# A change to a kernel

A Trainium2 kernel in raw Bass for eight cores. Each change is traced through the code before it is run; then its result is given, and at the end why.

## The inputs

From the reference program:

~~~python
kernel_name = 'mk_vit_tower_d1_tok_img256_r4_15c676'
~~~

The reference program's inputs, by name, type and shape, before any split over the cores:

~~~text
x: float32 [32, 64, 64, 64]
L0_tok_ln_q_w: float32 [64]
L0_tok_ln_q_b: float32 [64]
L0_tok_Wq: float32 [64, 64]
L0_tok_ln_kv_w: float32 [64]
L0_tok_ln_kv_b: float32 [64]
L0_tok_Wkv: float32 [128, 64]
L0_tok_proj_w: float32 [64, 64]
L0_tok_proj_b: float32 [64]
L0_attn_f_in_proj_w: float32 [256, 64]
L0_attn_f_in_proj_b: float32 [256]
L0_attn_f_x_proj_w: float32 [384, 128]
L0_attn_f_x_proj_b: float32 [384]
L0_attn_f_dt_bias: float32 [128]
L0_attn_f_A_log: float32 [128, 16]
L0_attn_f_D_skip: float32 [128]
L0_attn_f_out_proj_w: float32 [64, 128]
L0_attn_f_out_proj_b: float32 [64]
L0_attn_b_in_proj_w: float32 [256, 64]
L0_attn_b_in_proj_b: float32 [256]
L0_attn_b_x_proj_w: float32 [384, 128]
L0_attn_b_x_proj_b: float32 [384]
L0_attn_b_dt_bias: float32 [128]
L0_attn_b_A_log: float32 [128, 16]
L0_attn_b_D_skip: float32 [128]
L0_attn_b_out_proj_w: float32 [64, 128]
L0_attn_b_out_proj_b: float32 [64]
L0_attn_norm_w: float32 [64]
L0_attn_norm_b: float32 [64]
L0_attn_conv_w: float32 [64, 1, 3]
L0_attn_conv_b: float32 [64]
L0_ffn_gate_w: float32 [64, 16]
L0_ffn_gate_b: float32 [16]
L0_ffn_w1: float32 [16, 64, 128]
L0_ffn_w2: float32 [16, 64, 128]
L0_ffn_w3: float32 [16, 128, 64]
~~~

## The kernel

This version passes the check below. Parts that the changes do not touch are left out, as marked.

~~~python
from contextlib import contextmanager
import concourse.bass as bass
from concourse import mybir
F32 = mybir.dt.float32
F16 = mybir.dt.float16
BF16 = mybir.dt.bfloat16
ALU = mybir.AluOpType
ACT = mybir.ActivationFunctionType
AX = mybir.AxisListType
CORES = 8
BATCH, C, SIDE, STRIDE, HEADS = 32 // CORES, 64, 64, 4, 8
T = (SIDE // STRIDE) ** 2
N = STRIDE * STRIDE
PIX = N * T
HALVES = 2
STEPS = BATCH // HALVES
COLS = STEPS * T
DI, SN = 128, 16
SP = DI // HEADS
EXPERTS, HID = 16, 128
EPS = 1e-5
BANK = 512
CH = 2 * BANK
KCH = PIX // CH
RUNS = [("f", 0), ("f", 1), ("b", 0), ("b", 1)]
WIDE = HALVES * T
LANDINGS, DECAYS, STATES, HIDDENS = 8, 8, 16, 4
PAIRS = N // 2
PIECES = [(k, 2) for k in range(0, N - 2, 2)] + [(N - 2, 1), (N - 1, 1)]
PICKS = HALVES * T // 128
# ... lines 31 to 34 left out
    {"skip": 1, "out": 0, "centre": 1, "variance": 1, "gate": 2, "turn": 6},
]
ACT_AT = [
# ... lines 38 to 44 stand in the diff
    {"gated": 0, "scale": 1},
    {"gated": 0, "scale": 1},
    {"gated": 0, "add": 1, "scale": 2, "logits": 3, "second": 4, "tokens": 4, "weights": 5, "parts": 5},
]
POOL_AT = [
    {"dt": 2, "rest": 3, "low": 4},
# ... lines 51 to 55 left out
ACT_LAST = {"square": 3, "root": 6, "tokens": 8, "ratio": 12, "dispatch": 15}
DVE_LAST = {"gated": 1, "add": 3, "scale": 7, "logits": 9, "second": 10, "tokens": 12, "weights": 13, "parts": 14}
TQ = T // 4
PARTS = [("mean", 128), ("sum_c", 32), ("sum_d", 32), ("center", 128), ("ysel", 128), ("dup", 1),
# ... lines 60 to 70 left out
PACKED = _n
EARLY = AT["f_win"][0]
class Core:
    def __init__(self, nc):
        self.nc = nc
        self.sems = {}
        self.weights_in = nc.alloc_semaphore("weights_in")
        self.out_written = nc.alloc_semaphore("out_written")
        self.pack = nc.alloc_sbuf_tensor("pack", [128, PACKED], F32)
        self.bsel = nc.alloc_sbuf_tensor("bsel", [128, 4 * 128], F16)
# ... lines 81 to 83 left out
        self.wk = nc.alloc_sbuf_tensor("wk_folded", [128, 128], F32)
        self.wv = nc.alloc_sbuf_tensor("wv_folded", [128, 128], F32)
        self.cols = nc.alloc_sbuf_tensor("cols", [128, 16], F32)
        self.neg_a = nc.alloc_sbuf_tensor("neg_a", [128, 2 * SP], F32)
# ... lines 88 to 90 left out
        self.w_raw = nc.alloc_sbuf_tensor("w_raw", [128, 2 * EXPERTS * HID], F32)
# ... lines 92 to 97 left out
    def p(self, name, i=0, w=None):
        at, width = AT[name]
        return self.pack[:, at + i:at + i + (width if w is None else w)]
# ... lines 101 to 111 left out
    def take(self, words, dtype=F32):
        at, self.used = self.used, self.used + words
        assert self.used <= self.arena_words, self.used
        view = self.arena[:, at:at + words]
        return view if dtype == F32 else view.bitcast(dtype)
    def bank(self, b, n=1):
        return self.psum[:, b * BANK:(b + n) * BANK]
def attention_and_tower(core, xin, params, bsel, rsel, psel, weights, out):
    nc, p, S = core.nc, core.p, core.sem
    xt = [core.take(PIX) for _ in range(STEPS)]
    scaled = core.take(3 * 128)
    xsq = core.take(PIX)
    kq = core.take(PIX)
    mean_t = core.take(8 * T)
    v = [core.take(PIX) for _ in range(STEPS)]
# ... lines 127 to 133 stand in the diff
    top, den, rden = (core.take(TQ) for _ in range(3))
    slot = [core.bank(0, 2), core.bank(2, 2)]
# ... lines 136 to 142 stand in the diff
    q_bias, o_bias = core.cols[:, 0:1], core.cols[:, 2:3]
    def bcast_n(view, n):
# ... lines 145 to 158 stand in the diff
        @block.sync
        def _(sp):
# ... lines 161 to 168 stand in the diff
            sp.dma_start(core.rsel[:, :], rsel).then_inc(S("late_params_in"), 16)
            sp.dma_start(core.psel[:, :], psel).then_inc(S("late_params_in"), 16)
            for kept, source in zip((core.w_raw, core.sel, core.w3), weights):
                sp.dma_start(kept[:, :], source).then_inc(core.weights_in, 16)
            tower_sync(sp, core, t, tower_sem, out)
        @block.gpsimd
        def _(pool):
            def mean(s, par):
                for c in range(KCH):
                    pool.wait_ge(S(f"x_in{s}_{c}"), 16)
                pool.wait_ge(S("rf_sum"), s)
                x = xt[par]
                pool.tensor_tensor(mean_t, x[:, 0:8 * T], x[:, 8 * T:16 * T], ALU.add).then_inc(S("mean_part"), 1)
                for i, n in enumerate((4, 2)):
                    pool.wait_ge(S("mean_part"), 3 * s + i - 2)
                    pool.tensor_tensor(mean_t[:, 0:n * T], mean_t[:, 0:n * T], mean_t[:, n * T:2 * n * T], ALU.add)\
                        .then_inc(S("mean_part"), 1)
                pool.wait_ge(S("mean_part"), 3 * s)
# ... lines 187 to 207 stand in the diff
            def pre_x(s, c):
                if s > 0 and c == 0:
                    act.wait_ge(S("sum_x2"), s)
                act.wait_ge(S(f"x_in{s}_{c}"), 16)
                act.activation(xsq[:, chunk(c)], xt[s][:, chunk(c)], ACT.Square).then_inc(S("x_sq"), 1)
            def pre_rf(s):
                act.wait_ge(S("rf_sum"), s + 1)
                act.activation(rf_sq, rf, ACT.Square, scale=1.0 / N).then_inc(S("rf_sq"), 1)
            def base(s):
                act.wait_ge(S("bias_o"), 1)
                act.activation(core.h[:, bass.ds(s * T, T)], rf, ACT.Identity, bias=o_bias, scale=1.0 / N)\
                   .then_inc(S("h_base"), 1)
            def pre_q_square(s):
                act.wait_ge(S("q_stats"), s + 1)
                act.activation(q_musq, small[:, 0:T], ACT.Square, scale=1.0 / N).then_inc(S("q_musq"), 1)
            def pre_q_rstd(s):
                act.wait_ge(S("q_var"), s + 1)
                act.activation(q_rstd, q_rstd, ACT.Ln, bias=EPS).then_inc(S("q_ln"), 1)
                act.wait_ge(S("q_ln"), s + 1)
                act.activation(q_rstd, q_rstd, ACT.Exp, scale=-0.5).then_inc(S("q_rstd"), 1)
            def pre_x_square(s):
                act.wait_ge(S("sum_x"), s + 1)
                if s > 0:
                    act.wait_ge(S("x_var"), s)
                act.activation(musq, rows, ACT.Square).then_inc(S("x_musq"), 1)
            def pre_x_rstd(s, par):
                act.wait_ge(S("x_var"), s + 1)
# ... lines 235 to 290 stand in the diff
                dve.wait_ge(S("x_in0_0"), 16)
                for c in range(1, KCH):
                    dve.wait_ge(S(f"x_in0_{c}"), 16)
                    if c > 1:
                        dve.wait_ge(S("mean_first"), c - 1)
                    dve.tensor_tensor(mean_t[:, 0:CH], xt[0][:, chunk(0)] if c == 1 else mean_t[:, 0:CH],
                                      xt[0][:, chunk(c)], ALU.add).then_inc(S("mean_first"), 1)
                dve.wait_ge(S("mean_first"), KCH - 1)
# ... lines 299 to 305 left out
                dve.tensor_scalar(scaled[:, 128:256], p("wk"), p("lnkv_w"), None, ALU.mult)
                dve.tensor_scalar(scaled[:, 256:384], p("wv"), p("lnkv_w"), None, ALU.mult).then_inc(S("fold_scaled"), 1)
# ... lines 308 to 313 left out
                dve.tensor_scalar(core.cols[:, 0:1], fold_cols[:, 0:1], C ** -0.5, None, ALU.mult).then_inc(S("folded"), 1)
            def fold_out_bias():
                dve.wait_ge(S("bias_o_mm"), 1)
                dve.tensor_tensor(core.cols[:, 2:3], fold_cols[:, 2:3], p("proj_b"), ALU.add).then_inc(S("bias_o"), 1)
            def fold_late():
# ... lines 319 to 326 left out
                dve.tensor_scalar(p("b_win"), p("b_win"), p("norm_w"), None, ALU.mult)
                dve.wait_ge(S("a_exp"), 1)
                dve.tensor_scalar(core.neg_a[:, :], core.neg_a[:, :], -1.0, None, ALU.mult).then_inc(S("folded"), 1)
            def pre_q_var(s):
                dve.wait_ge(S("q_musq"), s + 1)
                dve.tensor_tensor(q_rstd, small[:, T:2 * T], q_musq, ALU.subtract).then_inc(S("q_var"), 1)
# ... lines 333 to 342 stand in the diff
                dve.tensor_tensor(rstd[par], rows, musq, ALU.subtract).then_inc(S("x_var"), 1)
            def weigh_k(s, c):
                dve.wait_ge(S("k_mm"), KCH * s + c + 1)
                if c == 0:
                    dve.wait_ge(S("q_out"), s + 1)
# ... lines 348 to 366 stand in the diff
                if i == 3 and s > 0:
                    dve.wait_ge(S("o_mm"), s)
                dve.tensor_tensor(av_sum if i == 3 else w[:, 0:n], w[:, 0:n], w[:, n:2 * n], ALU.add)\
                   .then_inc(S("av_sum" if i == 3 else "av_part"), 1)
            def halve_last(s, w):
                dve.wait_ge(S("av"), KCH * (s + 1))
                late = by_n(w)[:, :, T // 2:T]
                dve.tensor_tensor(late[:, 0:8], late[:, 0:8], late[:, 8:16], ALU.add).then_inc(S("av_part"), 1)
                dve.wait_ge(S("av_half"), 2)
            def finish(s):
                dve.wait_ge(S("o_mm"), s + 1)
# ... lines 378 to 446 stand in the diff
            def quarters(weights, source):
                for half in range(2):
                    for g in range(4):
                        view = by_n(source)[:, half * 8:half * 8 + 8, g * TQ:(g + 1) * TQ]
                        mm = pe.matmul(rows[32 * g:32 * g + 32, half * BANK:(half + 1) * BANK], weights, view,
                                       start=True, stop=True)
                return mm
            def fold():
# ... lines 455 to 458 left out
                pe.matmul(fold_cols[:, 0:1], p("wq"), p("lnq_b"), start=True, stop=True)
                pe.matmul(fold_cols[:, 1:2], p("wv"), p("lnkv_b"), start=True, stop=True).then_inc(S("fold_mm"), 1)
            def fold_out_bias():
                pe.wait_ge(S("folded"), 1)
# ... lines 463 to 469 stand in the diff
                    mm = pe.matmul(late_folds[:, C + i:C + i + 1], p("b_win", at, 128), p("norm_b"), start=True, stop=True)
                mm.then_inc(S("late_fold_mm"), 1)
            def pre_q(s):
# ... lines 473 to 485 stand in the diff
                    pe.wait_ge(S("s_scaled"), s)
                quarters(p("sum_c"), xt[par]).then_inc(S("sum_x"), 1)
            def pre_sum_squares(s):
                pe.wait_ge(S("x_sq"), KCH * (s + 1))
                pe.wait_ge(S("x_musq"), s + 1)
                quarters(p("sum_c"), xsq).then_inc(S("sum_x2"), 1)
            def project(weights, source, dst):
                for b in range(2):
# ... lines 494 to 584 stand in the diff
        take = core.take
        self.w_high, self.w_low = (take(EXPERTS * HID, F16) for _ in range(2))
        self.square = [take(T) for _ in range(2)]
        self.rstd = [take(T) for _ in range(2)]
        self.xi, self.zs, self.bm, self.cm = ([take(WIDE)] for _ in range(4))
        self.soft, self.dt, self.dx, self.rest = (take(WIDE) for _ in range(4))
        self.parts = [take(WIDE // 2, BF16) for _ in range(3)]
        self.rows = [take(4 * WIDE // 2, BF16)]
        self.landing = take(LANDINGS * WIDE)
        self.decay = take(DECAYS * WIDE)
# ... lines 595 to 601 left out
        self.tokens = [take(WIDE // 2, F16) for _ in range(2)]
        self.first, self.second = (take(PICKS * EXPERTS) for _ in range(2))
        self.top, self.pick, self.second_top, self.gap = (take(PICKS) for _ in range(4))
        self.dispatch_parts = take(PICKS * EXPERTS, F16)
        self.dispatch = [take(T // 2, F16) for _ in range(2)]
# ... lines 607 to 618 left out
    def norm_banks(self, i):
        if i in (0, 1, 5):
            bank = {0: self.y_bank[0], 1: self.high_bank, 5: self.y_bank[1]}[i]
# ... lines 622 to 625 left out
    def route_banks(self, j):
        bank = self.y_bank[j]
        return bank[:, 0:PICKS * EXPERTS], bank.bitcast(F16)[0:4 * EXPERTS, BANK:BANK + T]
    def route_tiles(self, j):
        w = PICKS * EXPERTS
        bank = self.y_bank[j]
        score, key, sent = (bank[:, w * i:w * (i + 1)] for i in (1, 2, 3))
        top, weight, ratio = (bank[:, 3 * T // 2 + PICKS * i:3 * T // 2 + PICKS * (i + 1)] for i in range(3))
# ... lines 634 to 637 left out
    at = n * WIDE % view.shape[-1]
# ... lines 639 to 641 left out
def tower_tensor(pe, core, t, S):
# ... lines 643 to 660 left out
        at, bank = {"xi": (0, t.low_bank), "z": (256, t.z_bank[r])}[name]
# ... lines 662 to 664 left out
    def project_xi(r, name):
        d, _ = RUNS[r]
        i, bank, freed = {"dtp": (0, t.low_bank, "xi"), "b": (1, t.b_bank[r], "z" if r else "xi"), "c": (2, t.low_bank, "dt_relu")}[name]
        pe.wait_ge(S(freed), r + 1)
        pe.matmul(bank, p(d + "_wx", 128 * i, 128), t.xi[r % 2], start=True, stop=True).then_inc(S(f"{name}_mm"), 1)
# ... lines 670 to 687 left out
    def skip(r):
        d, _ = RUNS[r]
# ... lines 690 to 719 left out
    def turn_dispatch(j):
        pe.wait_ge(S("dispatch_parts"), 2 * j + 2)
        for i in range(T // 128):
            mm = pe.transpose(t.route_banks(j)[1][:, 128 * i:128 * i + 128], t.dispatch_parts[:, 64 * i:64 * i + 64],
                              core.sel[:, 2 * EXPERTS * 128:])
        mm.then_inc(S("turned"), 1)
    def expert_in(j, e):
        n = EXPERTS * j + e
# ... lines 728 to 734 stand in the diff
            if n == 0 and which == 1:
                pe.wait_ge(S("scan"), SP * 4)
            if n >= 2:
                pe.wait_ge(S(used), n - 1)
            pe.matmul(bank[n % 2], t.w_high[:, at:at + HID], t.tokens[j], start=True, stop=False)
            pe.matmul(bank[n % 2], t.w_low[:, at:at + HID], t.tokens[j], start=False, stop=True).then_inc(S(name), 1)
        if e == 0:
            pe.wait_ge(S("dispatch"), j + 1)
# ... lines 743 to 756 left out
    def first(k):
        if k == 0:
            centre(0)
        if k == 1:
            variance(0)
        if k == 2:
# ... lines 763 to 772 stand in the diff
        project_in(1, "z")
        for r in range(4):
            at = PE_AT[r]
# ... lines 776 to 827 left out
def tower_chain(engine, t, S):
    def add_dt(r):
        engine.wait_ge(S("dt_ln"), r + 1)
        engine.wait_ge(S("dt_relu"), r + 1)
        engine.tensor_tensor(t.dt, t.dt, t.soft, ALU.add).then_inc(S("dt"), 1)
    def times_xi(r):
        engine.wait_ge(S("dt"), r + 1)
        engine.wait_ge(S("xi"), r + 1)
        if r >= 1:
            engine.wait_ge(S("dx_part"), 3 * r)
        engine.tensor_tensor(t.dx, t.dt, t.xi[r % 2], ALU.mult).then_inc(S("dx"), 1)
    def part_rest(r):
        engine.wait_ge(S("dx_part"), 3 * r + 1)
        engine.tensor_tensor(t.rest, t.dx, t.parts[0], ALU.subtract).then_inc(S("dx_rest"), 1)
    def part_low(r):
        engine.wait_ge(S("dx_part"), 3 * r + 2)
        engine.tensor_tensor(t.parts[2], t.rest, t.parts[1], ALU.subtract).then_inc(S("dx_part"), 1)
    return add_dt, times_xi, part_rest, part_low
def tower_scalar(act, core, t, S):
    p, x = core.p, core.x[:, :]
    def square(i):
        act.wait_ge(S("centred"), i + 1)
        if i >= 2:
            act.wait_ge(S("variance"), i - 1)
        bias = core.cols[:, 5:6] if i in (2, 3) else 0.0
        act.activation(t.square[i % 2], t.norm_banks(i)[0], ACT.Square, bias=bias).then_inc(S("squares"), 1)
    def inverse_root(i):
        act.wait_ge(S("variance"), i + 1)
        if i >= 2:
            act.wait_ge(S("x_ready"), i - 1)
        act.activation(t.rstd[i % 2], t.norm_banks(i)[1], ACT.Ln, bias=EPS).then_inc(S("rstd_ln"), 1)
        act.wait_ge(S("rstd_ln"), i + 1)
        act.activation(t.rstd[i % 2], t.rstd[i % 2], ACT.Exp, scale=-0.5).then_inc(S("rstd"), 1)
    def silu_xi(r):
        d, _ = RUNS[r]
# ... lines 863 to 869 left out
        d, _ = RUNS[r]
# ... lines 871 to 880 left out
        act.activation(t.soft, t.low_bank, ACT.Abs, bias=b_dt).then_inc(S("dt_abs"), 1)
# ... lines 882 to 884 left out
        act.activation(t.dt, t.low_bank, ACT.Relu, bias=b_dt).then_inc(S("dt_relu"), 1)
        act.wait_ge(S("dt_abs"), r + 1)
        act.activation(t.soft, t.soft, ACT.Exp, scale=-1.0).then_inc(S("dt_exp"), 1)
        act.wait_ge(S("dt_exp"), r + 1)
        act.activation(t.soft, t.soft, ACT.Ln, bias=1.0).then_inc(S("dt_ln"), 1)
    def plain(r, name, out, bank):
        d, _ = RUNS[r]
# ... lines 892 to 894 left out
        act.activation(out, bank, ACT.Identity, bias=p(f"{d}_b{name.upper()}")).then_inc(S(f"{name}_out"), 1)
    def part_high(r):
        act.wait_ge(S("dx"), r + 1)
        if r >= 1:
            act.wait_ge(S("dx_rows"), 48 * r)
            act.wait_ge(S("dx_mm"), SP * (r - 1) + 4)
        act.activation(t.parts[0], t.dx, ACT.Copy).then_inc(S("dx_part"), 1)
# ... lines 902 to 904 left out
    def decay(r, i):
        for k in (2 * i, 2 * i + 1):
# ... lines 907 to 914 left out
            act.activation(by_seq(wide(t.decay, n, 1))[:, :, 1:T], by_seq(wide(t.landing, n, 1))[:, :, 1:T], ACT.Exp,
                           scale=core.neg_a[:, at:at + 1]).then_inc(S("decay"), 1)
    def gelu():
        act.preload_act_table_set("gelu_and_others")
        act.wait_ge(S("conv"), 3)
        act.activation(t.conv, t.conv, ACT.Gelu, bias=p("conv_b")).then_inc(S("conv_gelu"), 1)
        act.preload_act_table_set("natural_log_exp_and_others")
    def tokens_high(j):
# ... lines 923 to 929 left out
    def ratio_exp(j):
        act.wait_ge(S("gap"), j + 1)
        act.activation(t.gap, t.gap, ACT.Exp).then_inc(S("ratio"), 1)
    def dispatch_out(j):
        act.wait_ge(S("turned"), j + 1)
        act.activation(t.dispatch[j][0:64, :], t.route_banks(j)[1], ACT.Copy).then_inc(S("dispatch"), 1)
    def silu_hidden(n):
        act.wait_ge(S("h1_mm"), n + 1)
        if n >= 2:
# ... lines 939 to 1002 stand in the diff
        n = SP * r + k
        pool.wait_ge(S("scan"), n + w)
        if k == 0:
            pool.wait_ge(S("c_out"), r + 1)
        part = wide(t.state, n, w).rearrange("p (k c) -> p k c", c=WIDE)
# ... lines 1008 to 1014 stand in the diff
        pool.tensor_tensor(core.h[:, :], core.h[:, :], t.conv, ALU.add).then_inc(S("conv_added"), 1)
    pool.wait_ge(core.sem("h_out"), 1)
    pool.memset(by_seq(t.decay)[:, :, 0:1], 0.0).then_inc(S("starts"), 1)
    for r in range(4):
        at = POOL_AT[r]
# ... lines 1020 to 1032 left out
def tower_vector(dve, core, t, S):
    add_dt, times_xi, part_rest, part_low = tower_chain(dve, t, S)
    p, x, h = core.p, core.x[:, :], core.h[:, :]
    def scale(i):
        dve.wait_ge(S("rstd"), i + 1)
        j = i % 2
        out, bias = half(x, j), 0.0
        if i in (2, 3):
            out, bias = half(x, j)[:, ::-1], core.cols[:, 5:6]
# ... lines 1042 to 1068 left out
        after, before = by_seq(t.conv)[:, :, 1:T], by_seq(t.conv)[:, :, 0:T - 1]
# ... lines 1070 to 1114 left out
    def pick_first(j):
        score, _, _, top, _, _ = t.route_tiles(j)
        pick_top(j, t.top, t.first)
        mark(dve.tensor_reduce(top, rows(score), AX.X, ALU.max))
    def pick_second(j):
        score, _, _, top, _, _ = t.route_tiles(j)
# ... lines 1121 to 1125 left out
    def weigh(j):
        _, _, sent, _, weight, ratio = t.route_tiles(j)
# ... lines 1128 to 1136 left out
    def split_dispatch(j):
# ... lines 1138 to 1144 left out
        parts = t.dispatch_parts.rearrange("p (t k u) -> p k t u", k=2, u=HALVES * EXPERTS)
# ... lines 1146 to 1148 left out
    def gate_hidden(n):
# ... lines 1150 to 1153 left out
        dve.tensor_tensor(t.hidden[n % HIDDENS], t.h2_bank[n % 2], t.act_h[n % 2], ALU.mult).then_inc(S("h12"), 1)
    def weigh_hidden(n):
        dve.wait_ge(S("d_mm"), n + 1)
        dve.wait_ge(S("h12"), n + 1)
        dve.tensor_tensor(t.hidden[n % HIDDENS], t.d_bank[n % 2], t.hidden[n % HIDDENS], ALU.mult).then_inc(S("hidden"), 1)
# ... lines 1159 to 1171 stand in the diff
            at = DVE_AT[r]
            for k in range(PAIRS):
                inject(r, k)
# ... lines 1175 to 1256 left out
    core = Core(nc)
# ... lines 1258 to 1274 left out
    mean = (same_half / 64).astype(f32)
# ... lines 1276 to 1278 left out
    sum_d = (i[:, None] // 8 == r[None] % 16).astype(f32)
    ysel = np.concatenate([(8 * j + i[:, None] % 8 == r[None]) for j in range(4)], 1).astype(f32)
    dup = -((i % 32) // 16).astype(f32).reshape(-1, 1)
    bsel = np.concatenate([(i[:, None] // 32 == g) & (i[:, None] % 16 == i[None] // 8) for g in range(4)], 1)
# ... lines 1283 to 1307 left out
        top, bottom = (lambda w: np.concatenate([w, zero])), (lambda w: np.concatenate([zero, w]))
        xp, xb = a["x_proj_w"], a["x_proj_b"]
        rows = np.concatenate([xd(xp[:DI]), nh(xp[DI:2 * DI]), nh(xp[2 * DI:])])
# ... lines 1311 to 1322 left out
    params = np.concatenate([pieces[name] for name, _ in PARTS], 1).astype(f32)
# ... lines 1324 to 1341 left out
~~~

## The check

Each version is built for the chip and then run in the instruction-level simulator with its race detector on. The run must end, and the outputs must be finite and agree with the reference within bounds. A version can fail by a data race, a semaphore race, a deadlock, NaN or inf, wrong values, a read of memory that it has not written, or a refusal by the build. The simulator fills memory that was never written with NaN and refuses most reads of bytes that still belong to an earlier tile.

## Change 1, to the kernel above

~~~diff
--- before.py
+++ after.py
@@ -38,7 +38,7 @@
     {"silu": 2, "softplus": 3, "parts": 5},
     {"square": 3, "root": 3, "silu": 3, "softplus": 4, "parts": 6},
     {"square": 3, "root": 3, "silu": 3, "softplus": 4, "parts": 6},
-    {"square": 4, "root": 4},
+    {"high_weights": (0, 1, 2, 3), "square": 4, "root": 4},
 ]
 DVE_AT = [
     {},
@@ -127,7 +127,7 @@
     rf, rf_sq, q_musq, q_rstd, q, av_sum = (core.take(T) for _ in range(6))
     musq = core.take(CH)
     rstd = [core.take(CH) for _ in range(2)]
-    prob = core.take(CH)
+    prob = [core.take(CH) for _ in range(STEPS)]
     gain = core.take(CH)
     hi = core.take(CH // 2, F16)
     prob16 = core.take(CH // 2, F16)
@@ -136,7 +136,7 @@
     rows = core.bank(4, 2)
     small = core.bank(6)
     qb = core.bank(7)
-    folds, fold_cols, late_folds = core.bank(2), core.bank(3), qb[:, T:]
+    folds, fold_cols, late_folds = core.bank(4), core.bank(5), qb[:, T:]
     core.used = 0
     t = Tower(core)
     tower_sem = lambda name: core.sem("tower_" + name)
@@ -145,14 +145,16 @@
         return view.unsqueeze(1).to_broadcast([128, n, view.shape[-1]])
     def by_n(view):
         return view.rearrange("p (n t) -> p n t", n=N)
-    def schedule(step):
-        for s in range(STEPS):
-            step(s, s % 2, front=True, back=s > 0, pre=s + 1 < STEPS)
-        step(STEPS, 0, front=False, back=True, pre=False)
-    def prob_slot(s, c):
-        return slot[(c + 1) % 2 if s == STEPS - 1 else 1]
-    def v_slot(s, c):
-        return slot[c % 2 if s == 0 else 0]
+    def uses(kind, s, *chunks):
+        return [(kind, s, c) for c in chunks]
+    slot_uses = (uses("v", 0, 0, 1, 2) + uses("k", 0, 0, 1, 2, 3) + uses("v", 0, 3) + uses("k", 1, 0, 1, 2, 3)
+                 + [use for c in range(KCH) for use in (("p", 0, c), ("v", 1, c))] + uses("p", 1, 0, 1, 2, 3))
+    slot_freed = {"v": "v_out", "k": "kq", "p": "av"}
+    def slot_of(kind, s, c):
+        return slot[slot_uses.index((kind, s, c)) % 2]
+    def slot_before(kind, s, c):
+        at = slot_uses.index((kind, s, c)) - 2
+        return None if at < 0 else (S(slot_freed[slot_uses[at][0]]), KCH * slot_uses[at][1] + slot_uses[at][2] + 1)
     def chunk(c):
         return slice(c * CH, (c + 1) * CH)
     with nc.Block() as block:
@@ -161,8 +163,8 @@
             def load_pixels(s):
                 for c in range(KCH):
                     sp.dma_start(xt[s][:, chunk(c)], xin[s][:, chunk(c)]).then_inc(S(f"x_in{s}_{c}"), 16)
+            sp.dma_start(core.pack[:, 0:EARLY], params[:, 0:EARLY]).then_inc(S("params_in"), 16)
             load_pixels(0)
-            sp.dma_start(core.pack[:, 0:EARLY], params[:, 0:EARLY]).then_inc(S("params_in"), 16)
             load_pixels(1)
             sp.dma_start(core.pack[:, EARLY:], params[:, EARLY:]).then_inc(S("late_params_in"), 16)
             sp.dma_start(core.bsel[:, :], bsel).then_inc(S("late_params_in"), 16)
@@ -187,21 +189,21 @@
                 pool.wait_ge(S("q_mm"), s)
                 pool.wait_ge(S("h_base"), s)
                 pool.tensor_tensor(rf, mean_t[:, 0:T], mean_t[:, T:2 * T], ALU.add).then_inc(S("rf_sum"), 1)
-            def step(s, par, front, back, pre):
-                if pre:
-                    mean(s + 1, 1 - par)
-                if front:
-                    pool.wait_ge(S("s_exp"), s + 1)
-                    pool.tensor_tensor(gain, prob, rstd[par], ALU.mult).then_inc(S("gain"), 1)
-                    pool.wait_ge(S("gain"), s + 1)
-                    pool.wait_ge(S("inv_den"), s + 1)
-                    pool.tensor_tensor(by_n(prob), by_n(gain), bcast_n(rden, N), ALU.mult).then_inc(S("prob"), 1)
-                if s == STEPS:
-                    for c in range(2):
-                        pool.wait_ge(S("av"), KCH * (s - 1) + c + 1)
-                        early = by_n(v[1 - par])[:, :, c * TQ:(c + 1) * TQ]
-                        pool.tensor_tensor(early[:, 0:8], early[:, 0:8], early[:, 8:16], ALU.add).then_inc(S("av_half"), 1)
-            schedule(step)
+            def weigh_prob(s):
+                pool.wait_ge(S("s_exp"), s + 1)
+                pool.tensor_tensor(gain, prob[s], rstd[s], ALU.mult).then_inc(S("gain"), 1)
+                pool.wait_ge(S("gain"), s + 1)
+                pool.wait_ge(S("inv_den"), s + 1)
+                pool.tensor_tensor(by_n(prob[s]), by_n(gain), bcast_n(rden, N), ALU.mult).then_inc(S("prob"), 1)
+            def halve_early(s, c):
+                pool.wait_ge(S("av"), KCH * s + c + 1)
+                early = by_n(v[s])[:, :, c * TQ:(c + 1) * TQ]
+                pool.tensor_tensor(early[:, 0:8], early[:, 0:8], early[:, 8:16], ALU.add).then_inc(S("av_half"), 1)
+            mean(1, 1)
+            weigh_prob(0)
+            weigh_prob(1)
+            halve_early(1, 0)
+            halve_early(1, 1)
             tower_gpsimd(pool, core, t, tower_sem)
         @block.scalar
         def _(act):
@@ -235,56 +237,63 @@
                 act.activation(rstd[par], rstd[par], ACT.Ln, bias=EPS).then_inc(S("x_ln"), 1)
                 act.wait_ge(S("x_ln"), s + 1)
                 act.activation(rstd[par], rstd[par], ACT.Exp, scale=-0.5).then_inc(S("x_rstd"), 1)
-            def v_out(s, par, c):
+            def v_out(s, c):
                 act.wait_ge(S("v_mm"), KCH * s + c + 1)
-                act.activation(v[par][:, c * CH:(c + 1) * CH], v_slot(s, c), ACT.Copy).then_inc(S("v_out"), 1)
-            def step(s, par, front, back, pre):
-                if front:
-                    v_out(s, par, 0)
-                if pre:
-                    pre_x(s + 1, 0)
-                if front:
-                    v_out(s, par, 1)
-                if pre:
-                    pre_rf(s + 1)
-                    pre_x(s + 1, 1)
-                if front:
-                    v_out(s, par, 2)
-                if pre:
-                    base(s + 1)
-                    pre_x(s + 1, 2)
-                if front and s == 0:
-                    v_out(s, par, 3)
-                if front:
-                    act.wait_ge(S("s_centred"), s + 1)
-                    act.activation(prob, prob, ACT.Exp).then_inc(S("s_exp"), 1)
-                if pre:
-                    pre_x(s + 1, 3)
-                    pre_q_square(s + 1)
-                    pre_q_rstd(s + 1)
-                if pre:
-                    pre_x_square(s + 1)
-                if front and s > 0:
-                    v_out(s, par, 3)
-                if front:
-                    act.wait_ge(S("prob"), s + 1)
-                    act.activation(hi, prob, ACT.Copy).then_inc(S("prob_hi"), 1)
-                if pre:
-                    pre_x_rstd(s + 1, 1 - par)
+                act.activation(v[s][:, c * CH:(c + 1) * CH], slot_of("v", s, c), ACT.Copy).then_inc(S("v_out"), 1)
+            def exp(s):
+                act.wait_ge(S("s_centred"), s + 1)
+                act.activation(prob[s], prob[s], ACT.Exp).then_inc(S("s_exp"), 1)
+            def prob_high(s):
+                act.wait_ge(S("prob"), s + 1)
+                if s > 0:
+                    act.wait_ge(S("prob16"), s)
+                act.activation(hi, prob[s], ACT.Copy).then_inc(S("prob_hi"), 1)
+            def bias_q(s):
+                act.wait_ge(S("q_scaled"), s + 1)
+                act.wait_ge(S("folded"), 1)
+                if s > 0:
+                    act.wait_ge(S("kq"), KCH * s)
+                act.activation(q, qb[:, 0:T], ACT.Identity, bias=q_bias).then_inc(S("q_out"), 1)
+            tower_first, tower_rest = tower_scalar(act, core, t, tower_sem)
             act.preload_act_table_set("natural_log_exp_and_others")
-            for c in range(KCH):
-                pre_x(0, c)
+            pre_x(0, 0)
+            pre_x(0, 1)
+            pre_x(0, 2)
+            v_out(0, 0)
+            pre_x(0, 3)
+            v_out(0, 1)
             pre_rf(0)
+            v_out(0, 2)
             pre_q_square(0)
             pre_q_rstd(0)
+            bias_q(0)
             pre_x_square(0)
-            pre_x_rstd(0, 0)
             base(0)
             act.wait_ge(S("late_params_in"), 64)
             act.activation(core.neg_a[:, 0:SP], p("f_alog"), ACT.Exp)
             act.activation(core.neg_a[:, SP:2 * SP], p("b_alog"), ACT.Exp).then_inc(S("a_exp"), 1)
-            schedule(step)
-            tower_scalar(act, core, t, tower_sem)
+            pre_x_rstd(0, 0)
+            pre_x(1, 0)
+            pre_rf(1)
+            base(1)
+            pre_x(1, 1)
+            v_out(0, 3)
+            pre_q_square(1)
+            pre_q_rstd(1)
+            bias_q(1)
+            pre_x(1, 2)
+            pre_x(1, 3)
+            exp(0)
+            pre_x_square(1)
+            prob_high(0)
+            pre_x_rstd(1, 1)
+            exp(1)
+            for c in range(KCH):
+                v_out(1, c)
+            tower_first(0)
+            prob_high(1)
+            tower_first(1)
+            tower_rest()
         @block.vector
         def _(dve):
             def mean_first():
@@ -333,10 +342,7 @@
             def pre_q(s):
                 dve.wait_ge(S("q_rstd"), s + 1)
                 dve.wait_ge(S("q_mm"), s + 1)
-                dve.tensor_tensor(q, qb[:, 0:T], q_rstd, ALU.mult).then_inc(S("q_scaled"), 1)
-                dve.wait_ge(S("q_scaled"), s + 1)
-                dve.wait_ge(S("folded"), 1)
-                dve.tensor_scalar(q, q, q_bias, None, ALU.add).then_inc(S("q_out"), 1)
+                dve.tensor_tensor(qb[:, 0:T], qb[:, 0:T], q_rstd, ALU.mult).then_inc(S("q_scaled"), 1)
             def pre_x(s, par):
                 dve.wait_ge(S("sum_x2"), s + 1)
                 dve.wait_ge(S("x_musq"), s + 1)
@@ -348,19 +354,19 @@
                     if s > 0:
                         dve.wait_ge(S("scores"), s)
                 dve.tensor_tensor(kq[:, c * CH:(c + 1) * CH].rearrange("p (n t) -> p n t", t=T),
-                                  slot[c % 2].rearrange("p (n t) -> p n t", t=T), bcast_n(q, CH // T), ALU.mult)\
+                                  slot_of("k", s, c).rearrange("p (n t) -> p n t", t=T), bcast_n(q, CH // T), ALU.mult)\
                    .then_inc(S("kq"), 1)
             def split_prob(s):
                 dve.wait_ge(S("prob_hi"), s + 1)
                 if s > 0:
                     dve.wait_ge(S("a_mm"), KCH * s)
-                dve.scalar_tensor_tensor(prob16, hi, p("dup"), prob, ALU.mult, ALU.add).then_inc(S("prob16"), 1)
-            def weigh_v(s, par, c):
+                dve.scalar_tensor_tensor(prob16, hi, p("dup"), prob[s], ALU.mult, ALU.add).then_inc(S("prob16"), 1)
+            def weigh_v(s, c):
                 dve.wait_ge(S("a_mm"), KCH * s + c + 1)
                 if c == 0:
                     dve.wait_ge(S("v_out"), KCH * (s + 1))
-                quarter = by_n(v[par])[:, :, c * TQ:(c + 1) * TQ]
-                dve.tensor_tensor(quarter, by_n(prob_slot(s, c)), quarter, ALU.mult).then_inc(S("av"), 1)
+                quarter = by_n(v[s])[:, :, c * TQ:(c + 1) * TQ]
+                dve.tensor_tensor(quarter, by_n(slot_of("p", s, c)), quarter, ALU.mult).then_inc(S("av"), 1)
             def halve_v(s, w, i):
                 dve.wait_ge(*((S("av"), KCH * (s + 1)) if i == 0 else (S("av_part"), 3 * s + i)))
                 n = 8 * T >> i
@@ -378,69 +384,64 @@
                 dve.wait_ge(S("h_base"), s + 1)
                 cols = core.h[:, bass.ds(s * T, T)]
                 dve.tensor_tensor(cols, qb[:, T:2 * T], cols, ALU.add).then_inc(S("h_out"), 1)
-            def step(s, par, front, back, pre):
-                if front:
-                    weigh_k(s, 0)
-                    weigh_k(s, 1)
-                    pre_x(s, par)
-                if s == STEPS:
-                    for i in range(1, 4):
-                        halve_v(s - 2, v[par], i)
-                if front:
-                    weigh_k(s, 2)
-                    weigh_k(s, 3)
-                if front and s > 0:
-                    fold_late()
-                if back:
-                    split_prob(s - 1)
-                if back:
-                    weigh_v(s - 1, 1 - par, 0)
-                if s == STEPS:
-                    finish(s - 2)
-                if front:
-                    dve.wait_ge(S("scores"), s + 1)
-                    dve.wait_ge(S("x_rstd"), s + 1)
-                    if back:
-                        dve.wait_ge(S("prob16"), s)
-                    dve.tensor_tensor(prob, rows, rstd[par], ALU.mult).then_inc(S("s_scaled"), 1)
-                    dve.wait_ge(S("s_scaled"), s + 1)
-                    dve.tensor_reduce(top, prob.rearrange("p (n t) -> p t n", n=N), AX.X, ALU.max)\
-                       .then_inc(S("s_max"), 1)
-                    dve.wait_ge(S("s_max"), s + 1)
-                    dve.tensor_tensor(by_n(prob), by_n(prob), bcast_n(top, N), ALU.subtract)\
-                       .then_inc(S("s_centred"), 1)
-                if back:
-                    weigh_v(s - 1, 1 - par, 1)
-                if back:
-                    weigh_v(s - 1, 1 - par, 2)
-                if pre:
-                    pre_q_var(s + 1)
-                if front:
-                    dve.wait_ge(S("s_exp"), s + 1)
-                    dve.tensor_reduce(den, prob.rearrange("p (n t) -> p t n", n=N), AX.X, ALU.add)\
-                       .then_inc(S("s_den"), 1)
-                    dve.wait_ge(S("s_den"), s + 1)
-                    dve.reciprocal(rden, den).then_inc(S("inv_den"), 1)
-                if back:
-                    weigh_v(s - 1, 1 - par, 3)
-                if pre:
-                    pre_q(s + 1)
-                if back and s < STEPS:
-                    halve_v(s - 1, v[1 - par], 0)
-                if s == STEPS:
-                    tower_first()
-                    halve_last(s - 1, v[1 - par])
-                    for i in range(1, 4):
-                        halve_v(s - 1, v[1 - par], i)
-                    finish(s - 1)
+            def centre_scores(s):
+                dve.wait_ge(S("scores"), s + 1)
+                dve.wait_ge(S("x_rstd"), s + 1)
+                dve.tensor_tensor(prob[s], rows, rstd[s], ALU.mult).then_inc(S("s_scaled"), 1)
+                dve.wait_ge(S("s_scaled"), s + 1)
+                dve.tensor_reduce(top, prob[s].rearrange("p (n t) -> p t n", n=N), AX.X, ALU.max).then_inc(S("s_max"), 1)
+                dve.wait_ge(S("s_max"), s + 1)
+                dve.tensor_tensor(by_n(prob[s]), by_n(prob[s]), bcast_n(top, N), ALU.subtract).then_inc(S("s_centred"), 1)
+            def sum_exp(s):
+                dve.wait_ge(S("s_exp"), s + 1)
+                dve.tensor_reduce(den, prob[s].rearrange("p (n t) -> p t n", n=N), AX.X, ALU.add).then_inc(S("s_den"), 1)
+                dve.wait_ge(S("s_den"), s + 1)
+                if s > 0:
+                    dve.wait_ge(S("prob"), s)
+                dve.reciprocal(rden, den).then_inc(S("inv_den"), 1)
             tower_first, tower_rest = tower_vector(dve, core, t, tower_sem)
-            mean_first()
             scale_weights()
             fold()
+            fold_out_bias()
+            mean_first()
             pre_q_var(0)
-            fold_out_bias()
             pre_q(0)
-            schedule(step)
+            weigh_k(0, 0)
+            weigh_k(0, 1)
+            pre_x(0, 0)
+            weigh_k(0, 2)
+            weigh_k(0, 3)
+            pre_q_var(1)
+            pre_q(1)
+            centre_scores(0)
+            weigh_k(1, 0)
+            weigh_k(1, 1)
+            sum_exp(0)
+            weigh_k(1, 2)
+            pre_x(1, 1)
+            weigh_k(1, 3)
+            fold_late()
+            split_prob(0)
+            centre_scores(1)
+            for c in range(KCH):
+                weigh_v(0, c)
+            for i in range(4):
+                halve_v(0, v[0], i)
+            finish(0)
+            sum_exp(1)
+            tower_first(0)
+            split_prob(1)
+            weigh_v(1, 0)
+            weigh_v(1, 1)
+            tower_first(1)
+            weigh_v(1, 2)
+            weigh_v(1, 3)
+            tower_first(2)
+            halve_last(1, v[1])
+            tower_first(3)
+            for i in range(1, 4):
+                halve_v(1, v[1], i)
+            finish(1)
             tower_rest()
         @block.tensor
         def _(pe):
@@ -463,7 +464,7 @@
                 pe.matmul(fold_cols[:, 2:3], p("proj"), core.cols[:, 1:2], start=True, stop=True).then_inc(S("bias_o_mm"), 1)
             def fold_late():
                 pe.wait_ge(S("late_params_in"), 64)
-                pe.wait_ge(S("q_scaled"), STEPS)
+                pe.wait_ge(S("q_out"), STEPS)
                 pe.matmul(late_folds[:, 0:C], p("f_wo")[0:C, :], p("center", 0, C)[0:C, :], start=True, stop=True)
                 pe.matmul(late_folds[:, C:C + 1], p("center"), p("f_bo"), start=True, stop=True)
                 for i, at in ((1, 0), (2, 256)):
@@ -473,13 +474,14 @@
                 pe.wait_ge(S("rf_sq"), s + 1)
                 if s > 0:
                     pe.wait_ge(S("q_var"), s)
-                    pe.wait_ge(S("q_scaled"), s)
+                    pe.wait_ge(S("q_out"), s)
                 pe.matmul(small[:, 0:T], p("mean"), rf, start=True, stop=True)
                 pe.matmul(small[:, T:2 * T], p("mean"), rf_sq, start=True, stop=True).then_inc(S("q_stats"), 1)
                 if s == 0:
                     pe.wait_ge(S("folded"), 1)
                 pe.matmul(qb[:, 0:T], core.wq[:, :], rf, start=True, stop=True).then_inc(S("q_mm"), 1)
             def pre_sum(s, par):
+                pe.wait_ge(S("bias_o"), 1)
                 for c in range(KCH):
                     pe.wait_ge(S(f"x_in{s}_{c}"), 16)
                 if s > 0:
@@ -494,91 +496,71 @@
                     mm = pe.matmul(dst[:, b * BANK:(b + 1) * BANK], weights, source[:, b * BANK:(b + 1) * BANK],
                                    start=True, stop=True)
                 return mm
-            def project_k(s, par, c):
-                if c == 0 and s > 0:
-                    pe.wait_ge(S("v_out"), KCH * s)
-                if c == 1 and s == 0:
-                    pe.wait_ge(S("bias_o"), 1)
-                if c == 1 and s > 0:
-                    pe.wait_ge(S("kq"), KCH * s)
-                if c >= 2:
-                    pe.wait_ge(S("kq"), KCH * s + c - 1)
-                project(core.wk[:, :], xt[par][:, c * CH:(c + 1) * CH], slot[c % 2]).then_inc(S("k_mm"), 1)
-            def project_v(s, par, c):
-                if s == 0 and c >= 2:
-                    pe.wait_ge(S("v_out"), c - 1)
-                elif s > 0 and c > 0:
-                    pe.wait_ge(S("v_out"), KCH * s + c)
-                else:
-                    pe.wait_ge(S("kq"), KCH * s + 3 + c)
-                project(core.wv[:, :], xt[par][:, c * CH:(c + 1) * CH], v_slot(s, c)).then_inc(S("v_mm"), 1)
+            def project_k(s, c):
+                if slot_before("k", s, c):
+                    pe.wait_ge(*slot_before("k", s, c))
+                project(core.wk[:, :], xt[s][:, chunk(c)], slot_of("k", s, c)).then_inc(S("k_mm"), 1)
+            def project_v(s, c):
+                if s == 0 and c == 0:
+                    pe.wait_ge(S("folded"), 1)
+                if s == 0:
+                    pe.wait_ge(S(f"x_in{s}_{c}"), 16)
+                if slot_before("v", s, c):
+                    pe.wait_ge(*slot_before("v", s, c))
+                project(core.wv[:, :], xt[s][:, chunk(c)], slot_of("v", s, c)).then_inc(S("v_mm"), 1)
             def spread_prob(s, c):
                 if c == 0:
                     pe.wait_ge(S("prob16"), s + 1)
-                    if s + 1 < STEPS:
-                        pe.wait_ge(S("kq"), KCH * (s + 2))
-                if s < STEPS - 1 and (c > 0 or s > 0):
-                    pe.wait_ge(S("av"), KCH * s + c)
-                elif s == STEPS - 1 and c == 1:
-                    pe.wait_ge(S("v_out"), KCH * STEPS)
-                elif s == STEPS - 1:
-                    pe.wait_ge(S("av"), KCH * s + max(0, c - 1))
-                project(core.bsel[:, c * 128:(c + 1) * 128], prob16, prob_slot(s, c)).then_inc(S("a_mm"), 1)
+                pe.wait_ge(*slot_before("p", s, c))
+                project(core.bsel[:, c * 128:(c + 1) * 128], prob16, slot_of("p", s, c)).then_inc(S("a_mm"), 1)
+            def sum_scores(s):
+                pe.wait_ge(S("kq"), KCH * (s + 1))
+                pe.wait_ge(S("x_var"), s + 1)
+                quarters(p("sum_d"), kq).then_inc(S("scores"), 1)
             def finish(s):
                 pe.wait_ge(S("av_sum"), s + 1)
                 pe.wait_ge(S("folded"), 2)
                 if s > 0:
                     pe.wait_ge(S("h_out"), s)
                 pe.matmul(qb[:, T:2 * T], p("proj"), av_sum, start=True, stop=True).then_inc(S("o_mm"), 1)
-            def step(s, par, front, back, pre):
-                if front:
-                    for c in range(KCH):
-                        project_k(s, par, c)
-                        if s == 0 and c == 1:
-                            pre_sum(0, 0)
-                        if c == (2 if s == 0 else 1):
-                            pre_sum_squares(s)
-                    if s > 0:
-                        fold_late()
-                    project_v(s, par, 0)
-                if front:
-                    pe.wait_ge(S("kq"), KCH * (s + 1))
-                    pe.wait_ge(S("x_var"), s + 1)
-                    quarters(p("sum_d"), kq).then_inc(S("scores"), 1)
-                if s == STEPS:
-                    finish(s - 2)
-                if back:
-                    spread_prob(s - 1, 0)
-                if front:
-                    project_v(s, par, 1)
-                if back:
-                    spread_prob(s - 1, 1)
-                if front:
-                    project_v(s, par, 2)
-                if s == 0:
-                    project_v(s, par, 3)
-                if back:
-                    spread_prob(s - 1, 2)
-                if pre:
-                    pre_q(s + 1)
-                if s == STEPS:
-                    tower_first(0)
-                if back:
-                    spread_prob(s - 1, 3)
-                if s == STEPS:
-                    tower_first(1)
-                    tower_first(2)
-                    tower_first(3)
-                    finish(s - 1)
-                if pre:
-                    pre_sum(s + 1, 1 - par)
-                if front and s > 0:
-                    project_v(s, par, 3)
             tower_first, tower_rest = tower_tensor(pe, core, t, tower_sem)
             fold()
+            project_v(0, 0)
+            fold_out_bias()
+            project_v(0, 1)
+            project_v(0, 2)
             pre_q(0)
-            fold_out_bias()
-            schedule(step)
+            pre_sum(0, 0)
+            project_k(0, 0)
+            project_k(0, 1)
+            pre_sum_squares(0)
+            project_k(0, 2)
+            project_k(0, 3)
+            project_v(0, 3)
+            sum_scores(0)
+            pre_q(1)
+            project_k(1, 0)
+            project_k(1, 1)
+            pre_sum(1, 1)
+            project_k(1, 2)
+            pre_sum_squares(1)
+            project_k(1, 3)
+            fold_late()
+            sum_scores(1)
+            for c in range(KCH):
+                spread_prob(0, c)
+                project_v(1, c)
+            finish(0)
+            tower_first(0)
+            tower_first(1)
+            tower_first(2)
+            spread_prob(1, 0)
+            spread_prob(1, 1)
+            tower_first(3)
+            spread_prob(1, 2)
+            spread_prob(1, 3)
+            tower_first(4)
+            finish(1)
             tower_rest()
 class Tower:
     def __init__(self, core):
@@ -728,7 +710,7 @@
         if e == 0:
             pe.wait_ge(S("tokens"), 3 * j + 3)
         if n == 0:
-            pe.wait_ge(S("w_split"), 1 + len(POOL_AT[3]["low_weights"]))
+            pe.wait_ge(S("w_split"), len(POOL_AT[3]["low_weights"]))
             pe.wait_ge(S("scan"), SP * 4 - 2)
         for which, bank, name, used in ((0, t.h1_bank, "h1_mm", "h1_act"), (1, t.h2_bank, "h2_mm", "h12")):
             at = (which * EXPERTS + e) * HID
@@ -763,10 +745,11 @@
             project_in(0, "xi")
         if k == 3:
             project_xi(0, "dtp")
+        if k == 4:
+            project_xi(0, "b")
+            project_xi(0, "c")
     def rest():
         centre(1)
-        project_xi(0, "b")
-        project_xi(0, "c")
         variance(1)
         project_in(0, "z")
         project_in(1, "xi")
@@ -939,64 +922,76 @@
             act.wait_ge(S("h12"), n - 1)
         act.activation(t.act_h[n % 2], t.h1_bank[n % 2], ACT.Silu).then_inc(S("h1_act"), 1)
     def split(r):
+        if r == 0:
+            part_high(r)
         plain(r, "b", t.bm[r % 2], t.b_bank[r])
-        part_high(r)
+        if r > 0:
+            part_high(r)
         plain(r, "c", t.cm[r % 2], t.low_bank)
         part_middle(r)
-    act.wait_ge(core.weights_in, 48)
-    act.activation(t.w_high, core.w_raw[:, :], ACT.Copy).then_inc(S("w_split"), 1)
-    square(0)
-    inverse_root(0)
-    act.preload_act_table_set("silu_and_others")
-    silu_xi(0)
-    act.preload_act_table_set("natural_log_exp_and_others")
-    softplus(0)
-    square(1)
-    split(0)
-    inverse_root(1)
-    for r in range(4):
-        for k in range(PAIRS):
-            decay(r, k)
-            at = ACT_AT[r]
-            if k == at.get("square"):
-                square(r + 1)
-            if k == at.get("root"):
-                inverse_root(r + 1)
-            if k == at.get("silu"):
+    def high_weights(i, n):
+        cols = slice(i * 2 * EXPERTS * HID // n, (i + 1) * 2 * EXPERTS * HID // n)
+        act.wait_ge(core.weights_in, 48)
+        act.activation(t.w_high[:, cols], core.w_raw[:, cols], ACT.Copy).then_inc(S("w_high"), 1)
+    def first(k):
+        if k == 0:
+            square(0)
+            inverse_root(0)
+            act.preload_act_table_set("silu_and_others")
+            silu_xi(0)
+            act.preload_act_table_set("natural_log_exp_and_others")
+        if k == 1:
+            softplus(0)
+            split(0)
+            square(1)
+            inverse_root(1)
+    def rest():
+        for r in range(4):
+            for k in range(PAIRS):
+                decay(r, k)
+                at = ACT_AT[r]
+                if k == at.get("square"):
+                    square(r + 1)
+                if k == at.get("root"):
+                    inverse_root(r + 1)
+                if k == at.get("silu"):
+                    act.preload_act_table_set("silu_and_others")
+                    if r == 0:
+                        silu_z(0)
+                    silu_xi(r + 1)
+                    silu_z(r + 1)
+                    act.preload_act_table_set("natural_log_exp_and_others")
+                if k == at.get("softplus"):
+                    softplus(r + 1)
+                if k == at.get("parts"):
+                    split(r + 1)
+                if k in at.get("high_weights", ()):
+                    high_weights(k, len(at["high_weights"]))
+            if r == 0:
+                gelu()
+        tokens_high(0)
+        ratio_exp(0)
+        dispatch_out(0)
+        act.preload_act_table_set("silu_and_others")
+        for e in range(EXPERTS):
+            silu_hidden(e)
+            if e == ACT_LAST["square"]:
+                square(5)
+            if e == ACT_LAST["root"]:
+                act.preload_act_table_set("natural_log_exp_and_others")
+                inverse_root(5)
                 act.preload_act_table_set("silu_and_others")
-                if r == 0:
-                    silu_z(0)
-                silu_xi(r + 1)
-                silu_z(r + 1)
+            if e == ACT_LAST["tokens"]:
+                tokens_high(1)
+            if e == ACT_LAST["ratio"]:
                 act.preload_act_table_set("natural_log_exp_and_others")
-            if k == at.get("softplus"):
-                softplus(r + 1)
-            if k == at.get("parts"):
-                split(r + 1)
-        if r == 0:
-            gelu()
-    tokens_high(0)
-    ratio_exp(0)
-    dispatch_out(0)
-    act.preload_act_table_set("silu_and_others")
-    for e in range(EXPERTS):
-        silu_hidden(e)
-        if e == ACT_LAST["square"]:
-            square(5)
-        if e == ACT_LAST["root"]:
-            act.preload_act_table_set("natural_log_exp_and_others")
-            inverse_root(5)
-            act.preload_act_table_set("silu_and_others")
-        if e == ACT_LAST["tokens"]:
-            tokens_high(1)
-        if e == ACT_LAST["ratio"]:
-            act.preload_act_table_set("natural_log_exp_and_others")
-            ratio_exp(1)
-            act.preload_act_table_set("silu_and_others")
-        if e == ACT_LAST["dispatch"]:
-            dispatch_out(1)
-    for e in range(EXPERTS):
-        silu_hidden(EXPERTS + e)
+                ratio_exp(1)
+                act.preload_act_table_set("silu_and_others")
+            if e == ACT_LAST["dispatch"]:
+                dispatch_out(1)
+        for e in range(EXPERTS):
+            silu_hidden(EXPERTS + e)
+    return first, rest
 def tower_gpsimd(pool, core, t, S):
     add_dt, times_xi, part_rest, part_low = tower_chain(pool, t, S)
     def times_c(r, k, w):
@@ -1008,7 +1003,7 @@
         pool.tensor_tensor(part, part, t.cm[r % 2].unsqueeze(1).to_broadcast([128, w, WIDE]), ALU.mult).then_inc(S("ch"), w)
     def low_weights(i, n):
         cols = slice(i * 2 * EXPERTS * HID // n, (i + 1) * 2 * EXPERTS * HID // n)
-        pool.wait_ge(S("w_split"), 1)
+        pool.wait_ge(S("w_high"), i + 1)
         pool.tensor_tensor(t.w_low[:, cols], core.w_raw[:, cols], t.w_high[:, cols], ALU.subtract).then_inc(S("w_split"), 1)
     def add_conv():
         pool.wait_ge(S("conv_gelu"), 1)
@@ -1159,13 +1154,17 @@
     def add_experts(j):
         dve.wait_ge(S("expert_mm"), EXPERTS * (j + 1))
         dve.tensor_tensor(half(h, j), t.y_bank[j][:, 0:T], half(h, j), ALU.add).then_inc(S("y_added"), 1)
-    def first():
-        scale(0)
+    def first(k):
+        if k == 0:
+            scale(0)
+        if k == 1:
+            add_dt(0)
+            times_xi(0)
+        if k == 2:
+            part_rest(0)
+        if k == 3:
+            part_low(0)
     def rest():
-        add_dt(0)
-        times_xi(0)
-        part_rest(0)
-        part_low(0)
         scale(1)
         convolve()
         for r in range(4):
~~~

### Trace

1. Hunks in diff order.
- `ACT_AT[3]` gains `high_weights`.
- `prob` becomes two buffers.
- `folds` and `fold_cols` move from banks 2 and 3 to 4 and 5.
- `slot_uses` replaces the slot formulas (banks 0-3).
- The params DMA moves ahead of the pixels.
- Pool order is written out flat.
- ACT gets `bias_q`, a flat order and a tower split into `first` and `rest`.
- DVE scales q in `qb` and gets a flat order. PE likewise, plus `bias_o` in `pre_sum`.
- The `w_split` count drops by one and `w_high` is new. `project_xi(0,"b"/"c")`, ACT `first` and DVE `first(k)` move early.

2. Slots by hand. Indices: v00=0, v01=1, v02=2, k00..k03=3..6, v03=7, k10..k13=8..11, p00=12, v10=13, p01=14, ..., v13=19, p10..p13=20..23. The PE stream issues the same sequence. Waits: v02 `v_out`1; k00 `v_out`2; k01 `v_out`3; k02 `kq`1; k03 `kq`2; v03 `kq`3; k10 `kq`4; k11 `v_out`4; k12 `kq`5; p00 `kq`7; v10 `kq`8; p01 `av`1; v11 `v_out`5; p10 `av`4; p11 `v_out`8; p12 `av`5; p13 `av`6. Each is the reader of the previous tenant of that bank pair, and readers use the same `slot_of`. The banks are closed.

3. Do the folds collide with `rows` (banks 4, 5)? The first rows write is `pre_sum(0)`, behind `pe.wait_ge(S("bias_o"), 1)`. That increment is DVE's last read of `fold_cols`, after `folded` 1. PE's own `fold_cols[:, 2:3]` write waits on `folded` 1. Closed.

4. q in bank 7. DVE writes `qb[:, 0:T]` in fp32 with one PSUM input, which is legal. ACT reads it after `q_scaled` s+1 and writes `q` after `kq` 4 for s=1, so the old `q` is no longer read. PE's next `qb` write waits `q_out` 1, and `fold_late` waits `q_out` 2. `finish` waits `folded` 2. No two engines meet in bank 7.

5. Does PE read pixels before they arrive? v(0,c) waits its own `x_in0_c`. k(0,c) follows `pre_sum(0)`, which waits for all. k(1,0) precedes `pre_sum(1,1)`, but `pre_q(1)` before it waits `rf_sq` 2, behind `rf_sum` 2, behind Pool's waits on all `x_in1`. Closed transitively.

6. `prob`, `gain`, `hi`, `rden`. `prob[1]` is its own buffer, so dropping the `prob16` wait is harmless. Pool's second `gain` write needs `s_exp` 2, which needs `centre_scores(1)`, issued after `split_prob(0)` waited for `prob_hi` 1 and therefore `prob` 1. `hi` is rewritten after `prob16` 1, `prob16` after `a_mm` 4, and `rden` after `prob` 1.

7. Early queues, tested for a cycle. ACT `pre_x_square(0)` needs `sum_x` 1, issued before k00. PE `pre_sum_squares(0)` needs `x_musq` 1. DVE `pre_x(0,0)` needs that sum after only k00 and k01. DVE `pre_q_var(1)` needs ACT `pre_q_square(1)`, after `v_out(0,3)`; v03 needs `kq` 3, already issued. `bias_q(1)` precedes `exp(0)`, and DVE `centre_scores(0)` follows `pre_q(1)` without needing `exp`. `pre_sum(1,1)` needs `s_scaled` 1, issued before `weigh_k(1,2)`. No cycle.

8. Late queues. ACT issues `exp(1)` before `v_out(1,c)`, and `centre_scores(1)` comes before `weigh_v(0,0)`. `prob_high(1)` follows tower `first(0)`, whose `xi` matmul is PE `tower_first(2)`, ahead of `spread_prob(1,0)`; its input is DVE `scale(0)`, ahead of `split_prob(1)`. DVE `add_dt(0)` waits for `dt_ln`, fed by PE `tower_first(3)`, after p11. p11 does not need `weigh_v(1,2)`. ACT `split(0)` needs `b_mm` after p13, which needs `av` 6, already given. `square(1)` needs h from `finish(1)`, and DVE parts 2 and 3 need only ACT operations before it. `part_high(0)` now comes before `plain(0,"b")`, so `part_rest` is fed. No cycle.

9. Halving counts. `halve_v(0,0..2)` gives `av_part` 3, and `halve_last(1)` makes 4; i=1 waits 3+1=4, i=2 waits 5, i=3 waits 6 and `o_mm` 1. Pool gives `av_half` 2 after `av` 5 and 6. The counts agree.

10. Arena overlay. The attention sum is 35,904 words, formerly 34,880; the arena limit is in left-out lines. Tower tiles restart at 0: `w_high`/`w_low` 0-4095 (xt[0]), `square` 4096, `xi[0]` 5120, `soft` 7168, `dt` 7680, `dx` 8192, `parts` 9216, `landing` 11008, `decay` 15104-19199. xt[1] is 4096-8191. Does `square(0)` overwrite pixels still projected? ACT passed `v_out(1,3)`, which waited `v_mm` 8, so no. `xsq` and `kq` ended with `scores` 2. `decay` reaches v[0] at 18816; the Pool memset waits `h_out` 1, after v[0] is halved. v[1] starts at 22912, beyond all these tiles.

11. Weights. `high_weights(k, 4)` covers 4 x 1024 columns. Pool piece i waits `w_high` i+1, and PE waits for `len(low_weights)` increments, now without ACT's one. This closes if the Pool list has four pieces; that line is left out. w_high reaches PE transitively through Pool.

12. Tower banks moved early. `project_xi(0,"b")` waits only `xi` 1 and can run while p12 and p13 are being read. If `b_bank[0]` lay in banks 0-3 that would collide, and the Trainium skill's PSUM page says two engines on one bank and quadrant raise an error. The bank assignments of `low_bank`, `y_bank[0]` and `b_bank[0]` are left out. Formerly `centre(0)` already ran between p12 and p13, so `y_bank[0]` is plausibly outside the slots; for the other two nothing printed decides. "c" waits `dt_relu` 1 for `low_bank`, and `dt_abs` precedes it on ACT.

13. ACT functions: `first(0)` restores the log/exp set before `softplus`. Copy and Identity sit in every set, as the skill's ScalarE page says of cheap fillers.

14. Weighing: every printed ordering closes. The riskiest new access is the `rows` reuse of banks 4 and 5, closed by `pe.wait_ge(S("bias_o"), 1)`. What remains includes the unprinted arena limit, the unprinted placement of `b_bank[0]` and `low_bank`, and the length of `low_weights`. A pass is forecast, with a bank race as the main alternative.

Verdict before the run: it passes the check (chance of passing: 77 in 100).

### Result

The version passed the check. It also gave the right result on a Trainium2 chip.

## Why change 1 passed

A near version deadlocked:

~~~text
DeadlockException: Deadlock detected!
simulate(): machine quiescent with 19 timeline(s) still parked — deadlock:
  Core 0: PE waits for ACT, ACT waits for PE.
  Core 0: PE is stuck at I-1624 (Matmult, kernel.py:496): v_out (Sem149) is 3 and must be >= 4. ACT I-390 (Activation, kernel.py:242) would add 1, but comes 2 instructions after I-387, where ACT is stuck; 4 more instructions would add to it.
  Core 0: ACT is stuck at I-387 (EventSemaphore, just before kernel.py:234): sum_x (Sem159) is 1 and must be >= 2. PE I-1639 (Matmult, kernel.py:452) would add 1, but comes 12 instructions after I-1624, wher
~~~

From that version to this one:

~~~diff
--- before.py
+++ after.py
@@ -278,4 +278,5 @@
             base(1)
             pre_x(1, 1)
+            v_out(0, 3)
             pre_q_square(1)
             pre_q_rstd(1)
@@ -285,5 +286,4 @@
             exp(0)
             pre_x_square(1)
-            v_out(0, 3)
             prob_high(0)
             pre_x_rstd(1, 1)
@@ -560,4 +560,5 @@
             spread_prob(1, 2)
             spread_prob(1, 3)
+            tower_first(4)
             finish(1)
             tower_rest()
@@ -745,8 +746,9 @@
         if k == 3:
             project_xi(0, "dtp")
+        if k == 4:
+            project_xi(0, "b")
+            project_xi(0, "c")
     def rest():
         centre(1)
-        project_xi(0, "b")
-        project_xi(0, "c")
         variance(1)
         project_in(0, "z")
@@ -921,6 +923,9 @@
         act.activation(t.act_h[n % 2], t.h1_bank[n % 2], ACT.Silu).then_inc(S("h1_act"), 1)
     def split(r):
+        if r == 0:
+            part_high(r)
         plain(r, "b", t.bm[r % 2], t.b_bank[r])
-        part_high(r)
+        if r > 0:
+            part_high(r)
         plain(r, "c", t.cm[r % 2], t.low_bank)
         part_middle(r)
~~~

The tight spot is the slot hand-over in the second step. In `slot_uses`, v(0,3) has index 7 and k(1,1) has index 9, so both use `slot[1]`. `slot_before("k", 1, 1)` therefore makes PE wait for `v_out` 4, the ACT copy `v_out(0, 3)`. On PE's queue `project_k(1, 1)` stands ahead of `pre_sum(1, 1)`, which gives `sum_x` 2. ACT's `pre_x_square(1)` waits for `sum_x` 2.

The near version issued `v_out(0, 3)` after `pre_x_square(1)`. Its message shows both sides: PE at I-1624 with `v_out` 3 needing 4, and ACT at I-387 with `sum_x` 1 needing 2. The copy, I-390, sits 2 instructions behind I-387; the matmul I-1639 sits 12 behind I-1624.

Here `v_out(0, 3)` stands after `pre_x(1, 1)`, ahead of `pre_q_square(1)`. It needs only `v_mm` 4, whose projection waits for `kq` 3, from `weigh_k(0, 2)`, which DVE issues before `pre_q_var(1)`. So PE passes k(1,1) without anything that ACT does later.

The other hunks of that diff do not touch this cycle. By reading, they remove a second one that the message does not report: the near version kept `project_xi(0, "b")` and `project_xi(0, "c")` behind PE's `finish(1)`. That matmul waits for DVE's `halve_v(1, v[1], 3)`, queued behind `part_rest(0)` and `part_low(0)`, which wait for parts that ACT's `split(0)` issued after its copies of those projections. Moving `v_out(0, 3)` alone would probably not have been enough.

The rule comes from the code and the message: a wait blocks everything behind it on its own queue, so the increment that frees a slot must not stand behind a wait for work queued after that slot's next writer.

The trace in hindsight. The forecast was right. Step 2 decided it by deriving "k11 `v_out`4", and step 7 placed `v_out(0,3)` ahead of `pre_q_square(1)` and fed it from `kq` 3. Step 7 never set `v_out` 4 against `sum_x` 2, the pair that deadlocked nearby, and step 14 named the reuse of banks 4 and 5 as the riskiest access instead.

The arena sum, 35,904 words, and the `av_part` counts recount correctly. Step 10 rested on an unprinted arena limit, step 11 on the unprinted length of `low_weights`, and step 12 on unprinted banks, with "plausibly" as a guess. The check found no fault in any of them, and the chip gave the right result.

To carry over. When a flat reordering lets one slot rotation serve several kinds of use, take each `slot_before` wait and check that the freeing copy is not queued behind a wait whose increment the blocked engine issues only after that slot's next write.
